# A change to a kernel

A Trainium2 kernel in raw Bass. Each change is traced through the code before it is run; then its result is given, and at the end why.

## The inputs

From the reference program:

~~~python
kernel_name = 'mk_vit_tower_d1_tok_img768_r4_f95233'
~~~

The reference program's inputs, by name, type and shape:

~~~text
x: float32 [64, 3, 96, 96]
L0_tok_proj_w: float32 [192, 768]
L0_tok_proj_b: float32 [192]
L0_tok_cls_token: float32 [1, 1, 192]
L0_tok_pos_embedding: float32 [1, 37, 192]
L0_attn_W_lin: float32 [576, 192]
L0_attn_b_lin: float32 [576]
L0_attn_conv_w: float32 [576, 1, 3]
L0_attn_conv_b: float32 [576]
L0_attn_W_out: float32 [192, 192]
L0_attn_b_out: float32 [192]
L0_attn_h_param: float32 [2, 192, 512]
L0_attn_win_b: float32 [1, 192, 1]
L0_attn_alphas: float32 [1, 192, 1]
L0_attn_Bmat: float32 [2, 1, 192, 1]
L0_ffn_weights_in: float32 [21, 192]
L0_ffn_weights_out: float32 [21, 192]
~~~

## The kernel

This version passes the check below. Parts that the changes do not touch are left out, as marked.

~~~python
from contextlib import ExitStack
import numpy as np
import concourse.bass as bass
from concourse import mybir
F32 = mybir.dt.float32
ALU = mybir.AluOpType
ACT = mybir.ActivationFunctionType
AX_X = mybir.AxisListType.X
IMAGES = 64
CHANNELS_IN, SIDE, PATCH = 3, 96, 16
PATCHES = (SIDE // PATCH) ** 2
SEQ = PATCHES + 1
POS = 40
TILE_IMAGES = 3
ROWS = TILE_IMAGES * POS
TILES = -(-IMAGES // TILE_IMAGES)
SLOTS = TILES * TILE_IMAGES
D = 192
KDIM = CHANNELS_IN * PATCH * PATCH
KCH = KDIM // 128
GROUPS = 3
DG = D // GROUPS
ORDERS = 2
ZC = (ORDERS + 1) * D
ZCH = [(c, min(128, ZC - c)) for c in range(0, ZC, 128)]
EPS = 1e-5
MAXLEN = 512
NODES = 21
TREE = 31
BATCH = 4
# ... lines 31 to 38 stand in the diff
            return ctx.enter_context(nc.sbuf_tensor(name, shape, F32))
        def sem(name):
            return ctx.enter_context(nc.semaphore(name))
        bank = [ctx.enter_context(nc.psum_tensor(f"bank{i}", [128, 512], F32)) for i in range(8)]
        ident_sb = sb("ident_sb", [128, 128])
        groupsum_sb = sb("groupsum_sb", [ROWS, ROWS])
        wproj_sb = sb("wproj_sb", [128, KCH, D])
        posb_sb = sb("posb_sb", [ROWS, 2, D])
        pos_sb = sb("pos_sb", [ROWS, D])
# ... lines 48 to 54 stand in the diff
        tconst_sb = sb("tconst_sb", [ROWS, 3, POS])
        neghalf = sb("neghalf", [ROWS, BATCH])
        xbuf = sb("xbuf", [128, BATCH, KCH * ROWS])
        h = sb("h", [ROWS, TILES, D])
        u = sb("u", [ROWS, 2 * BATCH, D])
        stats = sb("stats", [ROWS, 2, 6])
        mv = sb("mv", [ROWS, TILES, 2])
        vareps = sb("vareps", [ROWS, BATCH])
# ... lines 63 to 69 stand in the diff
        stage = sb("stage", [ROWS, BATCH, GROUPS, ORDERS + 1, DG])
        X3 = sb("X3", [ROWS, SLOTS, ORDERS + 1, DG])
        toep = [sb(f"toep{i}", [ROWS, DG, ROWS]) for i in range(ORDERS)]
        filt1 = sb("filt1", [ROWS, DG, POS])
        prep = toep[1][:, :, :].rearrange("p a b -> p (a b)").rearrange("p (n a b) -> p n a b", n=3, b=POS)
        hfilt, env = prep[:, 0:2], prep[:, 2]
# ... lines 76 to 84 stand in the diff
        def part(n):
            used[0] += n
            return tflat[:, used[0] - n:used[0]]
        act_ = [part(len(ts) * NODES).rearrange("p (t n) -> p t n", n=NODES) for ts in HALVES]
        sgn = [part(len(ts) * 15).rearrange("p (t n) -> p t n", n=15) for ts in HALVES]
        reach = [part(len(ts) * (TREE + 1)).rearrange("p (t n) -> p t n", n=TREE + 1) for ts in HALVES]
        coef = [part(len(ts) * (TREE + 1)).rearrange("p (t n) -> p t n", n=TREE + 1) for ts in HALVES]
        q = [part(len(ts) * 8).rearrange("p (t n) -> p t n", n=8) for ts in HALVES]
        last = [part(len(ts) * 6).rearrange("p (t n) -> p t n", n=6) for ts in HALVES]
        sums = [part(len(ts) * 2).rearrange("p (t n) -> p t n", n=2) for ts in HALVES]
# ... lines 95 to 100 stand in the diff
        ones_ready = sem("ones_ready")
        pos_ready = sem("pos_ready")
        tok_ready = sem("tok_ready")
        h_ready = sem("h_ready")
        st_ready = sem("st_ready")
        mv_ready = sem("mv_ready")
        ve_ready = sem("ve_ready")
        rstd_ready = sem("rstd_ready")
        u_ready = sem("u_ready")
        uT_ready = sem("uT_ready")
        uT_copied = sem("uT_copied")
        z_ready = sem("z_ready")
        tap2_ready = sem("tap2_ready")
        tap1_ready = sem("tap1_ready")
        zc_ready = sem("zc_ready")
        xs_ready = sem("xs_ready")
        v_ready = sem("v_ready")
        max_ready = sem("max_ready")
        exp_ready = sem("exp_ready")
        rsum_ready = sem("rsum_ready")
        gate_ready = sem("gate_ready")
        vtok_ready = sem("vtok_ready")
        moved = [sem(f"moved{k}") for k in range(2)]
        env_raw = sem("env_raw")
        env_exp = sem("env_exp")
        filt_step = sem("filt_step")
        norm_sum = sem("norm_sum")
        norm_all = sem("norm_all")
        norm_fix = sem("norm_fix")
        rnorm_ready = sem("rnorm_ready")
        toep_zero = sem("toep_zero")
        toep_in = [sem(f"toep_in{i}") for i in range(ORDERS)]
# ... lines 133 to 135 left out
        wout_ready = sem("wout_ready")
        vT_ready = sem("vT_ready")
        vT_copied = sem("vT_copied")
        o_ready = sem("o_ready")
# ... lines 140 to 143 left out
        rstd2_ready = sem("rstd2_ready")
        n2_ready = sem("n2_ready")
        n2T_ready = sem("n2T_ready")
        n2T_copied = sem("n2T_copied")
# ... lines 148 to 153 left out
        ffn_ready = sem("ffn_ready")
        out_ready = sem("out_ready")
        stored = sem("stored")
# ... lines 157 to 163 stand in the diff
            sp.dma_start(wproj_sb[:, :, :], wproj).then_inc(w_first, 16)
            def load(t):
                if t >= BATCH:
                    sp.wait_ge(tok_ready, t - BATCH + 1)
# ... lines 168 to 188 stand in the diff
                t0, s0 = 2 * p, (2 * p) % BATCH
                for j in range(TILE_IMAGES):
                    for g in range(GROUPS):
                        sp.dma_start(
                            X3[g * POS:(g + 1) * POS, TILE_IMAGES * t0 + j:TILE_IMAGES * (t0 + 1) + j + 1:TILE_IMAGES]
                            .rearrange("p b a d -> p b (a d)"),
                            stage[j * POS:(j + 1) * POS, s0:s0 + 2, g].rearrange("p t a d -> p t (a d)"),
                        ).then_inc(moved[p % 2], 16)
            def place(i):
                sp.wait_ge(filt_step, 9)
                sp.wait_ge(toep_zero, i + 1)
                src = hfilt[:, 0] if i == 0 else filt1[:, :, :]
# ... lines 201 to 214 stand in the diff
                sp.dma_start(out[:, 2 * p:2 * p + 2, :], h[:, 2 * p:2 * p + 2, :]).then_inc(stored, 16)
            sp.wait_ge(stored, 16 * len(PAIRS))
# ... lines 217 to 223 stand in the diff
                return nc.gpsimd.tensor_tensor(o, a, b, ALU.add)
            full = [ROWS, DG, POS]
            def over_pos(ap):
# ... lines 227 to 230 left out
            mult(env, over_pos(hpar_sb[:, 0]), over_ch(tconst_sb[:, 0])).then_inc(env_raw, 1)
            nc.gpsimd.memset(toep[0][:, :, :], 0.0).then_inc(toep_zero, 1)
            def rsqrt(g, var, mv_sem, ve_sem, out_sem):
                ts = STEPS[g]
                pool.wait_ge(mv_sem, ts[-1] + 1)
                nc.gpsimd.tensor_scalar(vareps[:, 0:len(ts)], mv[:, ts[0]:ts[-1] + 1, 1], EPS, None, ALU.add).then_inc(ve_sem, 1)
                pool.wait_ge(ve_sem, g + 1)
                nc.gpsimd.tensor_tensor(rstd[:, ts[0]:ts[-1] + 1], vareps[:, 0:len(ts)], neghalf[:, 0:len(ts)],
                                        ALU.pow).then_inc(out_sem, 1)
            pool.wait_ge(const_ready, 2)
# ... lines 241 to 243 left out
            add(env, env, over_pos(hpar_sb[:, 1])).then_inc(filt_step, 1)
            pool.wait_ge(filt_step, 1)
            mult(hfilt[:, 0], hfilt[:, 0], env).then_inc(filt_step, 1)
            mult(hfilt[:, 1], hfilt[:, 1], env).then_inc(filt_step, 1)
            def softmax_scale(t):
                pool.wait_ge(exp_ready, 2 * t + 2)
                pool.wait_ge(rsum_ready, t + 1)
                for i in range(ORDERS):
                    s = stage[:, t % BATCH, :, i, :]
                    ins = nc.gpsimd.tensor_scalar(s, s, rsum[:, t, i:i + 1], None, ALU.mult)
                ins.then_inc(gate_ready, 1)
            for g in range(len(STEPS)):
# ... lines 256 to 259 left out
                if g == 1:
                    pool.wait_ge(rnorm_ready, 1)
                    mult(hfilt[:, 0], hfilt[:, 0], over_ch(rnorm[:, 0])).then_inc(filt_step, 1)
                    mult(hfilt[:, 1], hfilt[:, 1], over_ch(rnorm[:, 1])).then_inc(filt_step, 1)
                if g == 2:
                    mult(env, over_pos(hpar_sb[:, 2]), over_ch(tconst_sb[:, 2])).then_inc(filt_step, 1)
                    pool.wait_ge(filt_step, 6)
                    add(hfilt[:, 0], hfilt[:, 0], env).then_inc(filt_step, 1)
                    pool.wait_ge(filt_step, 7)
                    mult(env, over_pos(hpar_sb[:, 3]), over_ch(tconst_sb[:, 2])).then_inc(filt_step, 1)
                    pool.wait_ge(filt_step, 8)
                    add(filt1[:, :, :], hfilt[:, 1], env).then_inc(filt_step, 1)
            pool.wait_ge(toep_in[0], 16 * GROUPS)
            pool.wait_ge(filt_step, 9)
# ... lines 274 to 277 left out
        def _(act):
            def evac_T(src, pair, ready, copied, dstA, dstB):
                act.wait_ge(ready, pair + 1)
                c = (2 * pair % BATCH) * ROWS
                nc.scalar.copy(dstA[:, c:c + 2 * ROWS], src[0:128, 0:2 * ROWS]).then_inc(copied, 1)
# ... lines 283 to 323 stand in the diff
            def gelu(k):
                act.wait_ge(logit_ready, k + 1)
                n = len(HALVES[k])
                nc.scalar.activation(act_[k], bank[3 if k == 0 else 6][0:ROWS, 0:n * NODES].rearrange("p (t n) -> p t n", n=NODES),
                                     ACT.Gelu).then_inc(gelu_ready, 1)
            def c_evac(g):
                act.wait_ge(cT_ready, g + 1)
                if g:
                    act.wait_ge(ffn_ready, 2 * g)
                n = len(STEPS[g]) * ROWS
                nc.scalar.copy(coefT[:, 0:n], bank[7][0:NODES, 0:n]).then_inc(cT_copied, 1)
            for g in range(len(STEPS)):
                for t in STEPS[g]:
# ... lines 337 to 351 stand in the diff
                return nc.vector.tensor_tensor(o, a, b, op)
            nc.vector.memset(uTB[64:65, :], 1.0).then_inc(ones_ready, 1)
            dve.wait_ge(w_first, 32)
            tt(pos_sb[:, :], posb_sb[:, 0], posb_sb[:, 1], ALU.add).then_inc(pos_ready, 1)
            dve.wait_ge(pos_ready, 1)
            def moments(t, h_sem, st_sem, mv_sem):
                dve.wait_ge(h_sem, t + 1)
# ... lines 359 to 425 stand in the diff
                    dve.wait_ge(y_ready, n + 1)
                    gate = X3[:, 0:IMAGES, i, k * BLK:(k + 1) * BLK].rearrange("p b d -> p d b")
                    v = X3[:, 0:IMAGES, ORDERS, k * BLK:(k + 1) * BLK].rearrange("p b d -> p d b")
                    y = bank[[0, 1, 4, 5][n % 4]][0:ROWS, :].rearrange("p (d b) -> p d b", d=BLK)
                    tt(ytmp[n % 2], y, gate, ALU.mult).then_inc(gated, 1)
                    dve.wait_ge(gated, n + 1)
                    tt(v, v, ytmp[n % 2], ALU.add).then_inc(v_added, 1)
                    n += 1
            def residual(ts):
                for t in ts:
                    dve.wait_ge(o_ready, t + 1)
                    tt(h[:, t], bank[4 + t % 2][0:ROWS, 0:D], h[:, t], ALU.add).then_inc(h2_ready, 1)
                    moments(t, h2_ready, st2_ready, mv2_ready)
            steps = [0]
            def link(ins):
                ins.then_inc(tree, 1)
                steps[0] += 1
                dve.wait_ge(tree, steps[0])
            def walk(k):
                ts = HALVES[k]
                a, s, r, c, qq = act_[k], sgn[k], reach[k], coef[k], q[k]
                dve.wait_ge(gelu_ready, k + 1)
                logits = bank[3 if k == 0 else 6][0:ROWS, 0:len(ts) * NODES].rearrange("p (t n) -> p t n", n=NODES)
                link(nc.vector.tensor_scalar(s, logits[:, :, 0:15], 0.0, None, ALU.is_gt))
                nc.vector.tensor_copy(r[:, :, 2:3], s[:, :, 0:1])
                nc.vector.tensor_scalar(r[:, :, 1:2], s[:, :, 0:1], -1.0, 1.0, ALU.mult, ALU.add)
                link(tt(c[:, :, 2:3], a[:, :, 0:1], s[:, :, 0:1], ALU.mult))
                link(tt(c[:, :, 1:2], a[:, :, 0:1], c[:, :, 2:3], ALU.subtract))
                for lo, hi in ((1, 3), (3, 7), (7, 15)):
                    w = hi - lo
                    right = slice(2 * lo + 2, 2 * hi + 1, 2)
                    left = slice(2 * lo + 1, 2 * hi, 2)
                    tt(r[:, :, right], r[:, :, lo:hi], s[:, :, lo:hi], ALU.mult)
                    link(tt(qq[:, :, 0:w], r[:, :, lo:hi], a[:, :, lo:hi], ALU.mult))
                    tt(r[:, :, left], r[:, :, lo:hi], r[:, :, right], ALU.subtract)
                    link(tt(c[:, :, right], qq[:, :, 0:w], s[:, :, lo:hi], ALU.mult))
                    link(tt(c[:, :, left], qq[:, :, 0:w], c[:, :, right], ALU.subtract))
                nl = NODES - 1
                nc.vector.tensor_reduce(sums[k][:, :, 0:1], c[:, :, nl:TREE], AX_X, ALU.add)
                link(nc.vector.tensor_reduce(sums[k][:, :, 1:2], r[:, :, nl:TREE], AX_X, ALU.add))
                link(nc.vector.tensor_copy(r[:, :, nl:nl + 1], sums[k][:, :, 1:2]))
                link(tt(last[k], r[:, :, 15:NODES], a[:, :, 15:NODES], ALU.mult))
                link(nc.vector.tensor_reduce(sums[k][:, :, 1:2], last[k], AX_X, ALU.add))
                link(tt(sums[k][:, :, 0:1], sums[k][:, :, 0:1], sums[k][:, :, 1:2], ALU.add))
# ... lines 470 to 557 stand in the diff
                n_pairs = len([p for p in range(len(PAIRS)) if p % 2 == k])
                pe.wait_ge(moved[k], 16 * MOVES * n_pairs)
            n = 0
            for i in range(ORDERS):
                pe.wait_ge(toep_in[i], 16 * GROUPS)
                for k in range(NBLK):
# ... lines 564 to 567 left out
                    for j in range(BLK):
                        d = k * BLK + j
                        ins = mm(bank[[0, 1, 4, 5][n % 4]][0:ROWS, j * IMAGES:(j + 1) * IMAGES], toep[i][:, d, :],
                                 X3[:, 0:IMAGES, ORDERS, d], start=True, stop=True)
# ... lines 572 to 610 stand in the diff
                for n_, t in enumerate(ts):
                    ins = nc.tensor.transpose(bank[7][0:NODES, n_ * ROWS:(n_ + 1) * ROWS],
                                              coef[half][:, t - HALVES[half][0], 0:NODES], ident_sb[0:ROWS, 0:ROWS])
                ins.then_inc(cT_ready, 1)
# ... lines 615 to 624 stand in the diff
                    ins.then_inc(ffn_ready, 1)
            for g, ts in enumerate(STEPS):
                for t in ts:
                    v_turn(t)
                    if t:
                        project(t - 1)
                if g == len(STEPS) - 1:
# ... lines 632 to 641 stand in the diff
    a = {k: np.asarray(v) for k, v in i.items()}
    side = SIDE // PATCH
    f = np.float32
# ... lines 645 to 647 left out
    xT = x.reshape(TILES, ROWS, KCH, 128).transpose(0, 3, 2, 1).reshape(TILES, 128, KCH * ROWS)
    wproj = a["L0_tok_proj_w"].T.reshape(KCH, 128, D).transpose(1, 0, 2)
    posb = np.zeros((TILE_IMAGES, POS, 2, D), f)
# ... lines 651 to 653 left out
    wl = a["L0_attn_W_lin"].T
    wlinB = np.zeros((65, ZC), f)
    wlinB[:64], wlinB[64] = wl[128:], a["L0_attn_b_lin"]
# ... lines 657 to 665 stand in the diff
    unused = np.ones((GROUPS, POS, POS), f)
    diag = np.zeros((GROUPS, POS, POS), f)
    t = (np.arange(MAXLEN, dtype=f) / f(MAXLEN - 1)).astype(f)
# ... lines 669 to 673 left out
    tconst = np.stack([tau, unused, diag], 2).reshape(ROWS, 3, POS)
    hpar = np.zeros((GROUPS, POS, 4, DG), f)
# ... lines 676 to 678 left out
        hpar[:, :, 2 + o] = a["L0_attn_Bmat"][o].reshape(GROUPS, 1, DG)
    groupsum = np.tile(np.eye(POS, dtype=f), (GROUPS, GROUPS))
    wi = np.zeros((256, NODES), f)
# ... lines 682 to 688 stand in the diff
    from concourse.bass_utils import run_bass_kernel_spmd
    nc = bacc.Bacc("TRN2", target_bir_lowering=False, num_devices=1)
    arrays, args = {}, []
# ... lines 692 to 698 left out
    rows = r.results[0]["out_rows"].reshape(TILE_IMAGES, POS, TILES, D).transpose(2, 0, 1, 3)
    return rows.reshape(SLOTS, POS, D)[:IMAGES, :SEQ]
~~~

## The check

Each version is built for the chip and then run in the instruction-level simulator with its race detector on. The run must end, and the outputs must be finite and agree with the reference within bounds. A version can fail by a data race, a semaphore race, a deadlock, NaN or inf, wrong values, a read of memory that it has not written, or a refusal by the build. The simulator fills memory that was never written with NaN and refuses most reads of bytes that still belong to an earlier tile.

## Change 1, to the kernel above

~~~diff
--- before.py
+++ after.py
@@ -31,8 +31,9 @@
 STEPS = [list(range(t, min(t + BATCH, TILES))) for t in range(0, TILES, BATCH)]
 BLK = 8
 NBLK = DG // BLK
-HALVES = [STEPS[0] + STEPS[1] + STEPS[2], STEPS[3] + STEPS[4] + STEPS[5]]
-def build(nc, xT, wproj, posb, wlinA, wlinB, convw, wout, hraw, hpar, tconst, ident, groupsum, wffi, wffo, out):
+LATE = 4
+HALVES = [sum(STEPS[:LATE], []), sum(STEPS[LATE:], [])]
+def build(nc, xT, wproj, posb, wlinA, wlinB, convw, woutA, woutB, hraw, hpar, tconst, ident, groupsum, wffi, wffo, out):
     ctx = ExitStack()
     with ctx:
         def sb(name, shape):
@@ -48,7 +49,8 @@
         wlinA_sb = sb("wlinA_sb", [128, ZC])
         wlinB_sb = sb("wlinB_sb", [65, ZC])
         convw_sb = sb("convw_sb", [128, len(ZCH), 4])
-        wout_sb = sb("wout_sb", [65, GROUPS, D])
+        woutA_sb = sb("woutA_sb", [128, D])
+        woutB_sb = sb("woutB_sb", [65, D])
         wffi_sb = sb("wffi_sb", [128, 2, NODES])
         wffo_sb = sb("wffo_sb", [NODES, D])
         hpar_sb = sb("hpar_sb", [ROWS, 4, DG])
@@ -63,7 +65,7 @@
         rstd = sb("rstd", [ROWS, TILES])
         uTA = sb("uTA", [128, BATCH * ROWS])
         uTB = sb("uTB", [65, BATCH * ROWS])
-        zc = sb("zc", [128, len(ZCH), BATCH * ROWS])
+        zc = sb("zc", [128, 2, len(ZCH), BATCH * ROWS])
         nmax = sb("nmax", [ROWS, TILES, ORDERS])
         esum = sb("esum", [ROWS, TILES, ORDERS])
         rsum = sb("rsum", [ROWS, TILES, ORDERS])
@@ -76,9 +78,10 @@
         norm = sb("norm", [ROWS, ORDERS, POS])
         rnorm = sb("rnorm", [ROWS, ORDERS, POS])
         xflat = xbuf[:, :, :].rearrange("p a b -> p (a b)")
-        zflat = zc[:, :, :].rearrange("p a b -> p (a b)")
+        zflat = zc[:, 0].rearrange("p a b -> p (a b)")
         ytmp = [zflat[0:ROWS, k * 512:(k + 1) * 512].rearrange("p (a b) -> p a b", a=BLK) for k in range(2)]
-        VT = [xflat[0:65, k * 360:(k + 1) * 360] for k in range(2)]
+        vTA = [xflat[:, k * ROWS:(k + 1) * ROWS] for k in range(2)]
+        vTB = [xflat[0:65, (2 + k) * ROWS:(3 + k) * ROWS] for k in range(2)]
         n2TA, n2TB = uTA, uTB
         tflat = toep[0][:, :, :].rearrange("p a b -> p (a b)")
         used = [0]
@@ -95,6 +98,7 @@
         coefT = toep[1][:, :, :].rearrange("p a b -> p (a b)")[0:NODES, 0:BATCH * ROWS]
         w_first = sem("w_first")
         w_rest = sem("w_rest")
+        w_late = sem("w_late")
         w_filt = sem("w_filt")
         x_in = [sem(f"x_in{k}") for k in range(BATCH)]
         const_ready = sem("const_ready")
@@ -157,7 +161,13 @@
         PAIRS = [[ts[k], ts[k + 1]] for ts in STEPS for k in range(0, len(ts), 2)]
         MOVES = GROUPS * TILE_IMAGES
         def f_bank(p):
-            return bank[3] if p < 6 else bank[p % 2]
+            return bank[(3, 0, 1, 4)[p % 4]]
+        def v_bank(t):
+            return bank[1 if t % 2 else 7]
+        def xs_bank(t):
+            return bank[3 if t % 2 else 6]
+        def tok_bank(t):
+            return bank[t % 2 if t < 2 * BATCH else 0]
         block = ctx.enter_context(nc.Block())
         @block.sync
         def _(sp):
@@ -168,21 +178,19 @@
                 sp.dma_start(xbuf[:, t % BATCH, :], xT[t]).then_inc(x_in[t % BATCH], 16)
             load(0)
             sp.dma_start(posb_sb[:, :, :], posb).then_inc(w_first, 16)
-            sp.dma_start(ident_sb[:, :], ident).then_inc(w_rest, 16)
             for t in STEPS[0][1:]:
                 load(t)
+            for dst, src in ((ident_sb[:, :], ident), (wlinA_sb[:, :], wlinA), (wlinB_sb[:, :], wlinB),
+                             (convw_sb[:, :, :], convw)):
+                sp.dma_start(dst, src).then_inc(w_rest, 16)
             sp.dma_start(hpar_sb[:, :, :], hpar).then_inc(w_filt, 16)
             sp.dma_start(tconst_sb[:, :, :], tconst).then_inc(w_filt, 16)
-            for dst, src in ((wlinA_sb[:, :], wlinA), (wlinB_sb[:, :], wlinB), (convw_sb[:, :, :], convw)):
-                sp.dma_start(dst, src).then_inc(w_rest, 16)
-            for t in STEPS[1][:1]:
+            for t in STEPS[1]:
                 load(t)
             sp.dma_start(hfilt, hraw).then_inc(w_filt, 16)
-            for dst, src in ((groupsum_sb[:, :], groupsum), (wout_sb[:, :, :], wout),
+            for dst, src in ((groupsum_sb[:, :], groupsum), (woutA_sb[:, :], woutA), (woutB_sb[:, :], woutB),
                              (wffi_sb[:, :, :], wffi), (wffo_sb[:, :], wffo)):
-                sp.dma_start(dst, src).then_inc(w_rest, 16)
-            for t in STEPS[1][1:]:
-                load(t)
+                sp.dma_start(dst, src).then_inc(w_late, 16)
             def move(p):
                 sp.wait_ge(gate_ready, 2 * p + 2)
                 sp.wait_ge(vtok_ready, 2 * p + 2)
@@ -201,14 +209,15 @@
                 for g in range(GROUPS):
                     a, b = g * POS, (g + 1) * POS
                     sp.dma_start(toep[i][a:b, :, a:b], src[a:b]).then_inc(toep_in[i], 16)
-            for g in range(len(STEPS)):
+            for g in range(len(STEPS) + 1):
                 if g + 2 < len(STEPS):
                     for t in STEPS[g + 2]:
                         load(t)
-                if g == 4:
+                if g == 5:
                     place(0)
-                for k in range(0, len(STEPS[g]), 2):
-                    move(STEPS[g][k] // 2)
+                if g:
+                    for k in range(0, len(STEPS[g - 1]), 2):
+                        move(STEPS[g - 1][k] // 2)
             place(1)
             for p in range(len(PAIRS)):
                 sp.wait_ge(out_ready, p + 1)
@@ -217,7 +226,7 @@
         @block.gpsimd
         def _(pool):
             nc.gpsimd.memset(neghalf[:, :], -0.5).then_inc(const_ready, 1)
-            nc.gpsimd.memset(zc[:, :, :], 0.0).then_inc(const_ready, 1)
+            nc.gpsimd.memset(zc[:, :, :, :], 0.0).then_inc(const_ready, 1)
             def mult(o, a, b):
                 return nc.gpsimd.tensor_tensor(o, a, b, ALU.mult)
             def add(o, a, b):
@@ -283,41 +292,47 @@
                 nc.scalar.copy(dstB[0:64, c:c + 2 * ROWS], src[0:64, 2 * ROWS:4 * ROWS]).then_inc(copied, 1)
             act.wait_ge(env_raw, 1)
             nc.scalar.activation(env, env, ACT.Exp).then_inc(env_exp, 1)
-            act.wait_ge(w_rest, 16 * 8)
+            act.wait_ge(w_rest, 16 * 4)
             act.wait_ge(const_ready, 2)
-            nz = 0
-            for g, ts in enumerate(STEPS):
-                if g:
-                    act.wait_ge(z_ready, 5 * g)
-                for p in (ts[0] // 2, ts[-1] // 2)[:len(ts) // 2]:
+            def last_tap(g, c):
+                n = len(ZCH) * g + c
+                m, imgs = ZCH[c][1], len(STEPS[g]) * TILE_IMAGES
+                act.wait_ge(z_ready, n + 1)
+                if g >= 2 and c == 0:
+                    act.wait_ge(v_ready, STEPS[g - 1][0])
+                dst = zc[0:m, g % 2, c, 0:imgs * POS].rearrange("p (b l) -> p b l", l=POS)[:, :, 0:SEQ]
+                src = bank[4 + n % 2][0:m, 0:imgs * SEQ].rearrange("p (b l) -> p b l", l=SEQ)
+                nc.scalar.activation(dst, src, ACT.Identity, bias=convw_sb[0:m, c, 3:4],
+                                     scale=convw_sb[0:m, c, 2:3]).then_inc(tap2_ready, 1)
+            def exponentials(t):
+                act.wait_ge(max_ready, t + 1)
+                if t >= BATCH:
+                    p = (t - BATCH) // 2
+                    act.wait_ge(moved[p % 2], 16 * MOVES * (p // 2 + 1))
+                for i in range(ORDERS):
+                    nc.scalar.activation(
+                        stage[:, t % BATCH, :, i, :],
+                        xs_bank(t)[0:ROWS, i * D:(i + 1) * D].rearrange("p (g d) -> p g d", g=GROUPS),
+                        ACT.Exp, bias=nmax[:, t, i:i + 1], accum_out=esum[:, t, i:i + 1]).then_inc(exp_ready, 1)
+            def u_evac(g):
+                for p in range(STEPS[g][0] // 2, STEPS[g][-1] // 2 + 1):
                     evac_T(bank[2], p, uT_ready, uT_copied, uTA, uTB)
-                imgs = len(ts) * TILE_IMAGES
-                for c, (c0, m) in enumerate(ZCH):
-                    act.wait_ge(z_ready, nz + 1)
-                    if g and c == 0:
-                        act.wait_ge(v_ready, ts[0])
-                    dst = zc[0:m, c, 0:imgs * POS].rearrange("p (b l) -> p b l", l=POS)[:, :, 0:SEQ]
-                    src = bank[4 + nz % 2][0:m, 0:imgs * SEQ].rearrange("p (b l) -> p b l", l=SEQ)
-                    nc.scalar.activation(dst, src, ACT.Identity, bias=convw_sb[0:m, c, 3:4],
-                                         scale=convw_sb[0:m, c, 2:3]).then_inc(tap2_ready, 1)
-                    nz += 1
-                for t in ts:
-                    act.wait_ge(max_ready, t + 1)
-                    if t >= BATCH:
-                        p = (t - BATCH) // 2
-                        act.wait_ge(moved[p % 2], 16 * MOVES * (p // 2 + 1))
-                    for i in range(ORDERS):
-                        nc.scalar.activation(
-                            stage[:, t % BATCH, :, i, :],
-                            bank[3 if t % 2 else 6][0:ROWS, i * D:(i + 1) * D].rearrange("p (g d) -> p g d", g=GROUPS),
-                            ACT.Exp, bias=nmax[:, t, i:i + 1], accum_out=esum[:, t, i:i + 1]).then_inc(exp_ready, 1)
+            u_evac(0)
+            for g in range(len(STEPS) + 1):
+                for c in range(len(ZCH)):
+                    if g < len(STEPS):
+                        last_tap(g, c)
+                    if g and 1 <= c <= len(STEPS[g - 1]):
+                        exponentials(STEPS[g - 1][c - 1])
+                if g + 1 < len(STEPS):
+                    u_evac(g + 1)
             def vT_evac(t):
                 act.wait_ge(vT_ready, t + 1)
                 if t >= 2:
                     act.wait_ge(o_ready, t - 1)
-                dst = VT[t % 2][0:64, :].rearrange("p (g j l) -> p j g l", g=GROUPS, j=TILE_IMAGES)
-                src = bank[t % 2][0:64, 0:3 * ROWS].rearrange("p (j g l) -> p j g l", g=GROUPS, j=TILE_IMAGES)
-                nc.scalar.copy(dst, src).then_inc(vT_copied, 1)
+                src = bank[t % 2][0:64, 0:3 * ROWS].rearrange("p (j g l) -> p g j l", g=GROUPS, j=TILE_IMAGES)
+                for g, dst in enumerate((vTA[t % 2][0:64], vTA[t % 2][64:128], vTB[t % 2][0:64])):
+                    nc.scalar.copy(dst.rearrange("p (j l) -> p j l", j=TILE_IMAGES), src[:, g]).then_inc(vT_copied, 1)
             def n2_evac(g):
                 for p in range(STEPS[g][0] // 2, STEPS[g][-1] // 2 + 1):
                     evac_T(bank[2], p, n2T_ready, n2T_copied, n2TA, n2TB)
@@ -337,15 +352,12 @@
                     vT_evac(t)
                 if g >= 1:
                     n2_evac(g - 1)
-                if g == 3:
+                if g == LATE:
                     gelu(0)
-                if g == 5:
-                    for gg in range(3):
-                        c_evac(gg)
-            n2_evac(5)
+            n2_evac(len(STEPS) - 1)
             gelu(1)
-            for gg in range(3, 6):
-                c_evac(gg)
+            for g in range(len(STEPS)):
+                c_evac(g)
         @block.vector
         def _(dve):
             def tt(o, a, b, op):
@@ -359,67 +371,83 @@
                 nc.vector.bn_stats(stats[:, t % 2], h[:, t]).then_inc(st_sem, 1)
                 dve.wait_ge(st_sem, t + 1)
                 nc.vector.bn_aggr(mv[:, t], stats[:, t % 2]).then_inc(mv_sem, 1)
-            def embed(g):
-                for t in STEPS[g]:
-                    dve.wait_ge(tok_ready, t + 1)
-                    tt(h[:, t], bank[t % 2][0:ROWS, 0:D], pos_sb[:, :], ALU.add).then_inc(h_ready, 1)
-                    moments(t, h_ready, st_ready, mv_ready)
-            def normalise(g, rstd_sem, out_sem):
-                dve.wait_ge(rstd_sem, g + 1)
-                for t in STEPS[g]:
+            def embed(t):
+                dve.wait_ge(tok_ready, t + 1)
+                tt(h[:, t], tok_bank(t)[0:ROWS, 0:D], pos_sb[:, :], ALU.add).then_inc(h_ready, 1)
+                moments(t, h_ready, st_ready, mv_ready)
+            def normalise(ts, rstd_sem, out_sem):
+                for t in ts:
+                    dve.wait_ge(rstd_sem, t // BATCH + 1)
                     nc.vector.tensor_scalar(u[:, t % (2 * BATCH)], h[:, t], mv[:, t, 0:1], rstd[:, t:t + 1],
                                             ALU.subtract, ALU.mult).then_inc(out_sem, 1)
-            embed(0)
-            normalise(0, rstd_ready, u_ready)
-            embed(1)
-            normalise(1, rstd_ready, u_ready)
-            nz = 0
-            for g, ts in enumerate(STEPS):
-                imgs = len(ts) * TILE_IMAGES
-                for c, (c0, m) in enumerate(ZCH):
-                    dst = zc[0:m, c, 0:imgs * POS].rearrange("p (b l) -> p b l", l=POS)
-                    src = bank[4 + nz % 2][0:m, 0:imgs * SEQ].rearrange("p (b l) -> p b l", l=SEQ)
-                    dve.wait_ge(tap2_ready, nz + 1)
-                    nc.vector.scalar_tensor_tensor(dst[:, :, 1:SEQ], src[:, :, 0:SEQ - 1], convw_sb[0:m, c, 1:2],
-                                                   dst[:, :, 1:SEQ], ALU.mult, ALU.add).then_inc(tap1_ready, 1)
-                    dve.wait_ge(tap1_ready, nz + 1)
-                    nc.vector.scalar_tensor_tensor(dst[:, :, 2:SEQ], src[:, :, 0:SEQ - 2], convw_sb[0:m, c, 0:1],
-                                                   dst[:, :, 2:SEQ], ALU.mult, ALU.add).then_inc(zc_ready, 1)
-                    nz += 1
-                if g + 2 < len(STEPS):
-                    embed(g + 2)
-                for t in ts:
-                    dve.wait_ge(xs_ready, t + 1)
-                    nc.vector.tensor_reduce(nmax[:, t, :],
-                                            bank[3 if t % 2 else 6][0:ROWS, 0:2 * D].rearrange("p (a d) -> p a d", a=2),
-                                            AX_X, ALU.max, negate=True).then_inc(max_ready, 1)
-                    dve.wait_ge(v_ready, t + 1)
-                    if t >= BATCH:
-                        p = (t - BATCH) // 2
-                        dve.wait_ge(moved[p % 2], 16 * MOVES * (p // 2 + 1))
-                    tt(stage[:, t % BATCH, :, ORDERS, :],
-                       bank[7][0:ROWS, 0:D].rearrange("p (g d) -> p g d", g=GROUPS),
-                       u[:, t % (2 * BATCH)].rearrange("p (g d) -> p g d", g=GROUPS), ALU.add).then_inc(vtok_ready, 1)
-                    dve.wait_ge(exp_ready, 2 * t + 2)
-                    nc.vector.reciprocal(rsum[:, t, :], esum[:, t, :]).then_inc(rsum_ready, 1)
-                if g + 2 < len(STEPS):
-                    dve.wait_ge(vtok_ready, ts[-1] + 1)
-                    normalise(g + 2, rstd_ready, u_ready)
-                if g == 0:
-                    dve.wait_ge(filt_step, 3)
-                    nc.vector.tensor_reduce(norm[:, :, :], hfilt.rearrange("p i d l -> p i l d"), AX_X, ALU.add,
-                                            apply_absolute_value=True).then_inc(norm_sum, 1)
-                if g == 1:
+            def first_taps(g, c):
+                n = len(ZCH) * g + c
+                m, imgs = ZCH[c][1], len(STEPS[g]) * TILE_IMAGES
+                dst = zc[0:m, g % 2, c, 0:imgs * POS].rearrange("p (b l) -> p b l", l=POS)
+                src = bank[4 + n % 2][0:m, 0:imgs * SEQ].rearrange("p (b l) -> p b l", l=SEQ)
+                dve.wait_ge(tap2_ready, n + 1)
+                nc.vector.scalar_tensor_tensor(dst[:, :, 1:SEQ], src[:, :, 0:SEQ - 1], convw_sb[0:m, c, 1:2],
+                                               dst[:, :, 1:SEQ], ALU.mult, ALU.add).then_inc(tap1_ready, 1)
+                dve.wait_ge(tap1_ready, n + 1)
+                nc.vector.scalar_tensor_tensor(dst[:, :, 2:SEQ], src[:, :, 0:SEQ - 2], convw_sb[0:m, c, 0:1],
+                                               dst[:, :, 2:SEQ], ALU.mult, ALU.add).then_inc(zc_ready, 1)
+            def maxima_and_v(t):
+                dve.wait_ge(xs_ready, t + 1)
+                nc.vector.tensor_reduce(nmax[:, t, :], xs_bank(t)[0:ROWS, 0:2 * D].rearrange("p (a d) -> p a d", a=2),
+                                        AX_X, ALU.max, negate=True).then_inc(max_ready, 1)
+                dve.wait_ge(v_ready, t + 1)
+                if t >= BATCH:
+                    p = (t - BATCH) // 2
+                    dve.wait_ge(moved[p % 2], 16 * MOVES * (p // 2 + 1))
+                tt(stage[:, t % BATCH, :, ORDERS, :], v_bank(t)[0:ROWS, 0:D].rearrange("p (g d) -> p g d", g=GROUPS),
+                   u[:, t % (2 * BATCH)].rearrange("p (g d) -> p g d", g=GROUPS), ALU.add).then_inc(vtok_ready, 1)
+            def inverse_sums(t):
+                dve.wait_ge(exp_ready, 2 * t + 2)
+                nc.vector.reciprocal(rsum[:, t, :], esum[:, t, :]).then_inc(rsum_ready, 1)
+            def at(g, k):
+                return STEPS[g][k:k + 1] if 0 <= g < len(STEPS) and k >= 0 else []
+            for t in STEPS[0]:
+                embed(t)
+            normalise(STEPS[0], rstd_ready, u_ready)
+            for t in STEPS[1]:
+                embed(t)
+            for g in range(len(STEPS) + 1):
+                if g == 2:
                     dve.wait_ge(norm_all, 1)
                     tt(norm[:, :, :], bank[3][0:ROWS, 2 * D:2 * D + 2 * POS].rearrange("p (i l) -> p i l", i=2),
                        tconst_sb[:, 1].unsqueeze(1).broadcast_to([ROWS, ORDERS, POS]), ALU.add).then_inc(norm_fix, 1)
                     dve.wait_ge(norm_fix, 1)
                     nc.vector.reciprocal(rnorm[:, :, :], norm[:, :, :]).then_inc(rnorm_ready, 1)
-            for g in range(GROUPS):
-                tt(wout_sb[0:DG, g, g * DG:(g + 1) * DG], wout_sb[0:DG, g, g * DG:(g + 1) * DG],
-                   ident_sb[0:DG, 0:DG], ALU.add).then_inc(wout_ready, 1)
+                for c in range(len(ZCH)):
+                    if g < len(STEPS):
+                        first_taps(g, c)
+                    for t in at(g - 1, c - 2):
+                        inverse_sums(t)
+                    for t in at(g + 1, c - 2):
+                        if t >= 2 * BATCH:
+                            dve.wait_ge(vtok_ready, t - 2 * BATCH + 1)
+                        normalise([t], rstd_ready, u_ready)
+                    for t in at(g + 2, c) if c < 3 else []:
+                        embed(t)
+                    for t in at(g - 1, c - 1):
+                        maxima_and_v(t)
+                for t in at(g + 1, 3):
+                    if t >= 2 * BATCH:
+                        dve.wait_ge(vtok_ready, t - 2 * BATCH + 1)
+                    normalise([t], rstd_ready, u_ready)
+                for t in at(g - 1, 3):
+                    inverse_sums(t)
+                for t in at(g + 2, 3):
+                    embed(t)
+                if g == 0:
+                    dve.wait_ge(filt_step, 3)
+                    nc.vector.tensor_reduce(norm[:, :, :], hfilt.rearrange("p i d l -> p i l d"), AX_X, ALU.add,
+                                            apply_absolute_value=True).then_inc(norm_sum, 1)
+            dve.wait_ge(w_late, 16 * 5)
+            tt(woutA_sb[:, 0:128], woutA_sb[:, 0:128], ident_sb[:, :], ALU.add).then_inc(wout_ready, 1)
+            tt(woutB_sb[0:64, 128:D], woutB_sb[0:64, 128:D], ident_sb[0:64, 0:64], ALU.add).then_inc(wout_ready, 1)
             for k in range(2):
-                nc.vector.memset(VT[k][64:65, :], 1.0).then_inc(wout_ready, 1)
+                nc.vector.memset(vTB[k][64:65, :], 1.0).then_inc(wout_ready, 1)
             n = 0
             for i in range(ORDERS):
                 for k in range(NBLK):
@@ -470,88 +498,101 @@
                 link(nc.vector.scalar_tensor_tensor(c[:, :, nl:nl + 1], a[:, :, nl:nl + 1], 5.0,
                                                     sums[k][:, :, 0:1], ALU.mult, ALU.add))
                 nc.vector.memset(c[:, :, 0:1], 0.0).then_inc(coef_ready, 1)
-            def finish(k):
-                for p in range(HALVES[k][0] // 2, HALVES[k][-1] // 2 + 1):
-                    dve.wait_ge(ffn_ready, p + 1)
-                    tt(h[:, 2 * p:2 * p + 2].rearrange("p t d -> p (t d)"), f_bank(p)[0:ROWS, 0:2 * D],
-                       h[:, 2 * p:2 * p + 2].rearrange("p t d -> p (t d)"), ALU.add).then_inc(out_ready, 1)
             for g in range(len(STEPS)):
                 residual(STEPS[g][:1])
                 if g >= 1:
                     if g >= 3:
                         dve.wait_ge(n2T_ready, STEPS[g - 3][-1] // 2 + 1)
-                    normalise(g - 1, rstd2_ready, n2_ready)
+                    normalise(STEPS[g - 1], rstd2_ready, n2_ready)
                 residual(STEPS[g][1:])
-                if g == 3:
-                    walk(0)
-            normalise(5, rstd2_ready, n2_ready)
-            finish(0)
+            normalise(STEPS[-1], rstd2_ready, n2_ready)
+            walk(0)
             walk(1)
-            finish(1)
+            for p in range(len(PAIRS)):
+                dve.wait_ge(ffn_ready, p + 1)
+                tt(h[:, 2 * p:2 * p + 2].rearrange("p t d -> p (t d)"), f_bank(p)[0:ROWS, 0:2 * D],
+                   h[:, 2 * p:2 * p + 2].rearrange("p t d -> p (t d)"), ALU.add).then_inc(out_ready, 1)
         @block.tensor
         def _(pe):
             mm = nc.tensor.matmul
-            def embed(g):
-                for t in STEPS[g]:
-                    pe.wait_ge(x_in[t % BATCH], 16 * (t // BATCH + 1))
-                    if t >= 2:
-                        pe.wait_ge(h_ready, t - 1)
-                    for c in range(KCH):
-                        ins = mm(bank[t % 2][0:ROWS, 0:D], xbuf[:, t % BATCH, c * ROWS:(c + 1) * ROWS],
-                                 wproj_sb[:, c, :], start=(c == 0), stop=(c == KCH - 1))
-                    ins.then_inc(tok_ready, 1)
-            def turn(g, src_sem, ready, copied):
-                for p in range(STEPS[g][0] // 2, STEPS[g][-1] // 2 + 1):
-                    pe.wait_ge(src_sem, 2 * p + 2)
-                    if p:
-                        pe.wait_ge(copied, 2 * p)
-                    for k in range(2):
-                        s = u[:, (2 * p + k) % (2 * BATCH), :]
-                        nc.tensor.transpose(bank[2][0:128, k * ROWS:(k + 1) * ROWS], s[:, 0:128], ident_sb[0:ROWS, 0:ROWS])
-                    for k in range(2):
-                        s = u[:, (2 * p + k) % (2 * BATCH), :]
-                        ins = nc.tensor.transpose(bank[2][0:64, (2 + k) * ROWS:(3 + k) * ROWS], s[:, 128:D],
-                                                  ident_sb[0:ROWS, 0:ROWS])
-                    ins.then_inc(ready, 1)
+            def embed(t):
+                pe.wait_ge(x_in[t % BATCH], 16 * (t // BATCH + 1))
+                if t >= 2 * BATCH:
+                    pe.wait_ge(h_ready, t)
+                elif t >= 2:
+                    pe.wait_ge(h_ready, t - 1)
+                for c in range(KCH):
+                    ins = mm(tok_bank(t)[0:ROWS, 0:D], xbuf[:, t % BATCH, c * ROWS:(c + 1) * ROWS],
+                             wproj_sb[:, c, :], start=(c == 0), stop=(c == KCH - 1))
+                ins.then_inc(tok_ready, 1)
+            def turn(p, src_sem, ready, copied):
+                pe.wait_ge(src_sem, 2 * p + 2)
+                if p:
+                    pe.wait_ge(copied, 2 * p)
+                for k in range(2):
+                    s = u[:, (2 * p + k) % (2 * BATCH), :]
+                    nc.tensor.transpose(bank[2][0:128, k * ROWS:(k + 1) * ROWS], s[:, 0:128], ident_sb[0:ROWS, 0:ROWS])
+                for k in range(2):
+                    s = u[:, (2 * p + k) % (2 * BATCH), :]
+                    ins = nc.tensor.transpose(bank[2][0:64, (2 + k) * ROWS:(3 + k) * ROWS], s[:, 128:D],
+                                              ident_sb[0:ROWS, 0:ROWS])
+                ins.then_inc(ready, 1)
+            def in_project(g, c):
+                n = len(ZCH) * g + c
+                (c0, m), imgs = ZCH[c], len(STEPS[g]) * TILE_IMAGES
+                pe.wait_ge(uT_copied, STEPS[g][-1] + 1)
+                if n >= 2:
+                    pe.wait_ge(zc_ready, n - 1)
+                dst = bank[4 + n % 2][0:m, 0:imgs * SEQ].rearrange("p (b l) -> p b l", l=SEQ)
+                for w, src, rows, a in ((wlinA_sb, uTA, 128, True), (wlinB_sb, uTB, 65, False)):
+                    rhs = src[0:rows, 0:imgs * POS].rearrange("p (b l) -> p b l", l=POS)[:, :, 0:SEQ]
+                    ins = mm(dst, w[0:rows, c0:c0 + m], rhs, start=a, stop=not a)
+                ins.then_inc(z_ready, 1)
+            def turn_back(t):
+                g = t // BATCH
+                pe.wait_ge(zc_ready, len(ZCH) * (g + 1))
+                if t >= 2:
+                    pe.wait_ge(exp_ready, 2 * (t - 1))
+                    pe.wait_ge(vtok_ready, t - 1)
+                if t == BATCH + 1:
+                    pe.wait_ge(norm_fix, 1)
+                cols = slice((t % BATCH) * ROWS, (t % BATCH + 1) * ROWS)
+                for c in range(3):
+                    ins = nc.tensor.transpose(xs_bank(t)[0:ROWS, c * 128:(c + 1) * 128], zc[:, g % 2, c, cols], ident_sb[:, :])
+                ins.then_inc(xs_ready, 1)
+                nc.tensor.transpose(v_bank(t)[0:ROWS, 0:128], zc[:, g % 2, 3, cols], ident_sb[:, :])
+                nc.tensor.transpose(v_bank(t)[0:ROWS, 128:D], zc[0:64, g % 2, 4, cols],
+                                    ident_sb[0:64, 0:64]).then_inc(v_ready, 1)
+            def at(g, k):
+                return STEPS[g][k:k + 1] if 0 <= g < len(STEPS) and k >= 0 else []
             pe.wait_ge(w_first, 32)
-            embed(0)
-            embed(1)
-            pe.wait_ge(w_rest, 16 * 8)
+            for t in STEPS[0]:
+                embed(t)
+            for t in STEPS[1]:
+                embed(t)
+            pe.wait_ge(w_rest, 16 * 4)
             pe.wait_ge(const_ready, 2)
             pe.wait_ge(ones_ready, 1)
-            nz = 0
-            for g, ts in enumerate(STEPS):
-                turn(g, u_ready, uT_ready, uT_copied)
-                imgs = len(ts) * TILE_IMAGES
-                pe.wait_ge(uT_copied, ts[-1] + 1)
-                for c, (c0, m) in enumerate(ZCH):
-                    if nz >= 2:
-                        pe.wait_ge(zc_ready, nz - 1)
-                    dst = bank[4 + nz % 2][0:m, 0:imgs * SEQ].rearrange("p (b l) -> p b l", l=SEQ)
-                    for w, src, rows, a in ((wlinA_sb, uTA, 128, True), (wlinB_sb, uTB, 65, False)):
-                        rhs = src[0:rows, 0:imgs * POS].rearrange("p (b l) -> p b l", l=POS)[:, :, 0:SEQ]
-                        ins = mm(dst, w[0:rows, c0:c0 + m], rhs, start=a, stop=not a)
-                    ins.then_inc(z_ready, 1)
-                    nz += 1
-                if g + 2 < len(STEPS):
-                    embed(g + 2)
-                pe.wait_ge(zc_ready, nz)
-                for t in ts:
-                    b = bank[3 if t % 2 else 6]
-                    if t >= 2:
-                        pe.wait_ge(exp_ready, 2 * (t - 1))
-                    cols = slice((t % BATCH) * ROWS, (t % BATCH + 1) * ROWS)
-                    for c in range(3):
-                        ins = nc.tensor.transpose(b[0:ROWS, c * 128:(c + 1) * 128], zc[:, c, cols], ident_sb[:, :])
-                    ins.then_inc(xs_ready, 1)
-                    if t >= 1:
-                        pe.wait_ge(vtok_ready, t)
-                    nc.tensor.transpose(bank[7][0:ROWS, 0:128], zc[:, 3, cols], ident_sb[:, :])
-                    nc.tensor.transpose(bank[7][0:ROWS, 128:D], zc[0:64, 4, cols],
-                                        ident_sb[0:64, 0:64]).then_inc(v_ready, 1)
-                if g == 0:
+            for p in range(2):
+                turn(p, u_ready, uT_ready, uT_copied)
+            for g in range(len(STEPS) + 1):
+                for c in range(len(ZCH)):
+                    if g < len(STEPS):
+                        in_project(g, c)
+                    for t in at(g - 1, c - 1):
+                        turn_back(t)
+                    for t in at(g + 2, c) if c < 3 else []:
+                        embed(t)
+                for t in at(g + 1, 0):
+                    turn(t // 2, u_ready, uT_ready, uT_copied)
+                for t in at(g + 2, 3):
+                    embed(t)
+                for t in at(g + 1, 2):
+                    turn(t // 2, u_ready, uT_ready, uT_copied)
+                if g == 1:
                     pe.wait_ge(norm_sum, 1)
-                    pe.wait_ge(exp_ready, 2 * len(ts))
+                    pe.wait_ge(w_late, 16 * 5)
+                    pe.wait_ge(exp_ready, 2 * BATCH)
                     mm(bank[3][0:ROWS, 2 * D:2 * D + 2 * POS], groupsum_sb[:, :],
                        norm[:, :, :].rearrange("p i l -> p (i l)"), start=True, stop=True).then_inc(norm_all, 1)
             for k in range(2):
@@ -572,39 +613,36 @@
                     ins.then_inc(y_ready, 1)
                     n += 1
             pe.wait_ge(v_added, n)
-            pe.wait_ge(wout_ready, 5)
+            pe.wait_ge(wout_ready, 4)
             def v_turn(t):
                 if t >= 2:
-                    pe.wait_ge(vT_copied, t - 1)
+                    pe.wait_ge(vT_copied, 3 * (t - 1))
                 for j in range(TILE_IMAGES):
                     ins = nc.tensor.transpose(bank[t % 2][0:64, j * ROWS:(j + 1) * ROWS],
                                               X3[:, TILE_IMAGES * t + j, ORDERS, :], ident_sb[0:ROWS, 0:ROWS])
                 ins.then_inc(vT_ready, 1)
             def project(t):
-                pe.wait_ge(vT_copied, t + 1)
+                pe.wait_ge(vT_copied, 3 * (t + 1))
                 if t >= 2:
                     pe.wait_ge(h2_ready, t - 1)
-                for g in range(GROUPS):
-                    rows = 65 if g == 0 else 64
-                    w = VT[t % 2][0:rows, g * ROWS:(g + 1) * ROWS]
-                    ins = mm(bank[4 + t % 2][0:ROWS, 0:D], w, wout_sb[0:rows, g, :],
-                             start=(g == 0), stop=(g == GROUPS - 1))
-                ins.then_inc(o_ready, 1)
+                mm(bank[4 + t % 2][0:ROWS, 0:D], vTA[t % 2], woutA_sb[:, :], start=True, stop=False)
+                mm(bank[4 + t % 2][0:ROWS, 0:D], vTB[t % 2], woutB_sb[:, :], start=False, stop=True).then_inc(o_ready, 1)
             def logits(g):
-                turn(g, n2_ready, n2T_ready, n2T_copied)
+                for p in range(STEPS[g][0] // 2, STEPS[g][-1] // 2 + 1):
+                    turn(p, n2_ready, n2T_ready, n2T_copied)
                 pe.wait_ge(n2T_copied, STEPS[g][-1] + 1)
-                half = 0 if g < 3 else 1
+                half = 0 if g < LATE else 1
                 for t in STEPS[g]:
                     o = (t - HALVES[half][0]) * NODES
                     dst = bank[3 if half == 0 else 6][0:ROWS, o:o + NODES]
                     c = (t % BATCH) * ROWS
                     mm(dst, n2TA[:, c:c + ROWS], wffi_sb[:, 0, :], start=True, stop=False)
                     ins = mm(dst, n2TB[0:64, c:c + ROWS], wffi_sb[0:64, 1, :], start=False, stop=True)
-                if g in (2, 5):
+                if g in (LATE - 1, len(STEPS) - 1):
                     ins.then_inc(logit_ready, 1)
             def tree_out(g):
                 ts = STEPS[g]
-                half = 0 if g < 3 else 1
+                half = 0 if g < LATE else 1
                 pe.wait_ge(coef_ready, half + 1)
                 if g:
                     pe.wait_ge(cT_copied, g)
@@ -615,10 +653,8 @@
                 pe.wait_ge(cT_copied, g + 1)
                 for k in range(0, len(ts), 2):
                     p = ts[k] // 2
-                    if p < 6 and p:
-                        pe.wait_ge(out_ready, p)
-                    if p >= 8:
-                        pe.wait_ge(out_ready, p - 1)
+                    if p >= 4:
+                        pe.wait_ge(out_ready, p - 3)
                     for m in range(2):
                         ins = mm(f_bank(p)[0:ROWS, m * D:(m + 1) * D], coefT[:, (k + m) * ROWS:(k + m + 1) * ROWS],
                                  wffo_sb[:, :], start=True, stop=True)
@@ -632,10 +668,8 @@
                     project(TILES - 1)
                 if g >= 1:
                     logits(g - 1)
-            for g in range(3):
-                tree_out(g)
-            logits(5)
-            for g in range(3, len(STEPS)):
+            logits(len(STEPS) - 1)
+            for g in range(len(STEPS)):
                 tree_out(g)
 _SHAPE_OUT = [ROWS, TILES, D]
 def _laid_out(i):
@@ -657,9 +691,9 @@
     cw = np.zeros((len(ZCH) * 128, 4), f)
     cw[:ZC, 0:3], cw[:ZC, 3] = a["L0_attn_conv_w"][:, 0], a["L0_attn_conv_b"]
     convw = cw.reshape(len(ZCH), 128, 4).transpose(1, 0, 2)
-    wout = np.zeros((65, GROUPS, D), f)
-    wout[:64] = a["L0_attn_W_out"].T.reshape(GROUPS, DG, D).transpose(1, 0, 2)
-    wout[64, 0] = a["L0_attn_b_out"]
+    wo = a["L0_attn_W_out"].T
+    woutB = np.zeros((65, D), f)
+    woutB[:64], woutB[64] = wo[128:], a["L0_attn_b_out"]
     hraw = np.zeros((GROUPS, POS, ORDERS, DG, POS), f)
     hp = a["L0_attn_h_param"][:, :, :SEQ].reshape(ORDERS, GROUPS, DG, SEQ).transpose(1, 0, 2, 3)
     tau = np.zeros((GROUPS, POS, POS), f)
@@ -682,7 +716,7 @@
     wi[:D] = a["L0_ffn_weights_in"].T
     wffi = wi.reshape(2, 128, NODES).transpose(1, 0, 2)
     return dict(xT=xT, wproj=wproj, posb=posb.reshape(ROWS, 2, D), wlinA=wl[:128], wlinB=wlinB, convw=convw,
-                wout=wout, hraw=hraw.reshape(ROWS, ORDERS, DG, POS), hpar=hpar.reshape(ROWS, 4, DG), tconst=tconst,
+                woutA=wo[:128], woutB=woutB, hraw=hraw.reshape(ROWS, ORDERS, DG, POS), hpar=hpar.reshape(ROWS, 4, DG), tconst=tconst,
                 ident=np.eye(128, dtype=f), groupsum=groupsum, wffi=wffi, wffo=a["L0_ffn_weights_out"])
 def kernel(**inputs):
     import concourse.bacc as bacc
~~~

### Trace

1. The diff, hunk by hunk.
 - `LATE = 4`: `HALVES` becomes 16 + 6 tiles. `build` takes `woutA, woutB`.
 - `woutA_sb [128, D]` and `woutB_sb [65, D]` replace `wout_sb`.
 - `zc` gains a slot axis of 2.
 - `zflat` becomes slot 0. `vTA`/`vTB` replace `VT` inside `xbuf`.
 - Semaphore `w_late` is added.
 - Bank maps change: `f_bank` (3,0,1,4), `v_bank` (7/1), `xs_bank` (6/3), `tok_bank` (0/1, then 0).
 - SP: load order, `w_rest`/`w_late` split, moves one step later, `place(0)` at g == 5.
 - Pool: the memset covers both slots.
 - ACT: `last_tap` and `exponentials` interleave. `u_evac` moves to the step's end, `vT_evac` makes three copies, and `gelu`/`c_evac` move.
 - DVE: interleaved pipeline, new `wout` additions, walks and finish at the end.
 - PE: matching pipeline, two-matmul `project`, reordered `tree_out`.
 - Host: `woutA`, `woutB`.

2. Space. Constants and weights up to `tconst_sb`/`neghalf` come to 16,584 bytes per partition. `xbuf` 11,520, `h` 16,896, `u` 6,144, small statistics 328, `uTA`+`uTB` 3,840, `zc` 2*5*480*4 = 19,200, softmax statistics 528, `stage` 9,216, `X3` 50,688, `toep` 61,440, `filt1` 10,240, norms 640. The total is 207,264. The Trainium skill's SBUF page gives about 208 KiB usable, 212,992. It fits with about 5,500 bytes left, enough for small alignment pads.

3. Weight semaphores. `w_rest` now has four DMAs (ident, wlinA, wlinB, convw), and ACT and PE wait `16 * 4`. `w_late` has five, and PE (before groupsum) and DVE (before `woutA_sb`) wait `16 * 5`. Both waits are the full total, so partial increments cannot meet them. DVE reads convw only after `tap2_ready`, which ACT raises after `w_rest`. Closed.

4. `zc` slots. Can `last_tap(2,0)` overwrite slot 0 while step 0 is still being transposed? It waits `v_ready >= STEPS[1][0]` = 4, all four tiles of step 0. The v transposes follow the x transposes in the PE's program order, and matmuls complete in that order. For g = 5 the wait is 16, which covers step 3. Padding columns stay zero from the memset of both slots. Closed.

5. `uTA`/`uTB`. The wait `z_ready, 5 * g` is removed. `u_evac(g + 1)` now comes after `last_tap(g, 4)`, which waits `z_ready >= 5g + 5`, so every `in_project` of step g has finished. PE also issues `turn` for step g+1 after those matmuls. `uT_copied` gains two per pair, and `STEPS[g][-1] + 1` gives 4, 8, …, 22. Closed.

6. PSUM in the pipeline.
 - `in_project` n waits `zc_ready >= n - 1`, so banks 4/5 are free of chunk n-2.
 - `turn_back(t)` waits `exp_ready >= 2(t-1)` and `vtok_ready >= t-1`, so tile t-2 has left `xs_bank` and `v_bank`.
 - Bank 1 moves from odd tokens to v. `embed(8)` waits `h_ready >= 8`, so token 7 was read before `turn_back(1)`.
 - From t = 8, bank 0 waits `h_ready >= t`.
 - The norm matmul writes bank 3 after `exp_ready >= 8`. Tile 5, the next user of bank 3, waits `norm_fix`, after DVE's read. No collision.

7. Does the interleaving deadlock? Middle trip g = 2:
 - PE c=0 runs `in_project` 10 and embeds tile 16. c=1 runs 11, `turn_back(4)` and embed 17. c=2 runs 12, `turn_back(5)` and embed 18. c=3 and c=4 run 13, 14 and `turn_back(6)`, `(7)`.
 - ACT takes tap c, then the exponentials of tile 4 + c - 1.
 - DVE takes the first taps, the inverse sums of the previous tile, a normalise of step 3, an embed, then the maxima.
 - `inverse_sums(4)` at c=2 follows taps whose ACT instruction comes after exp(4).
 - `turn_back(6)` needs exp(4), which ACT issues at c=1.
 - PE's `turn` of step 3 needs `u_ready` 14, from normalises at c=2 and c=3, then 16 from the last one after c=4. No cycle among these three.
 - At g = 6 only tiles 20 and 21 remain: `turn_back` at c=1,2, exponentials at c=1,2, inverse sums at c=2,3. The queues agree.

8. Pool side. DVE normalises step g+1 at c=2 of trip g, before `inverse_sums` of step g-1 is complete. This needs Pool to have run `rsqrt(g+1)` without first finishing the softmax of step g-1. The lines that order `rsqrt` and `softmax_scale` (256-259) are left out. With `rsqrt(g+2)` ahead of softmax(g), it fits: `mv_ready` is complete at the end of DVE trip g, and the previous softmax also. The other order would stop. The printed lines show no cycle. The `rnorm_ready` wait at Pool g == 1 is met by DVE at the start of trip 2, from `norm_all` at the end of PE trip 1.

9. SP. At SP index g the loads of step g+2 wait tokens of step g+1, which PE embedded in trip g-1. Then come the moves of step g-1. Exponentials of step g-1 in trip g need moves of step g-2, issued at SP index g-1. `place(0)` at index 5 waits `filt_step` 9, which Pool reaches at its g == 2. Each `moved[k]` is waited at its exact total before the stage slot's reuse. Closed.

10. `u` reuse. `normalise([t])` for t >= 8 waits `vtok_ready >= t - 7`, which is tile t-8. Its maxima come at c = k+1, its normalise at c = k+2, or after c = 4 for k = 3. The wait is always already issued. In the second phase, tile 20 overwrites tile 12's slot. DVE has `o_ready` 22, and PE issued that project after `logits(3)`. Closed.

11. Output projection. `src[:, g]` is `[64, 3, 40]`. It goes to partitions 0:64 and 64:128 of `vTA` and 0:64 of `vTB`. Is an output starting at partition 64 with an input at 0 a problem? Both start on quadrant boundaries, dim 0 steps one row, and the Trainium skill's Vector page judges input and output quadrants separately; for ScalarE it does not say. Channels (g d) match `wo[:128]` and `wo[128:]`. Identity goes on both diagonals, and bias row 64 meets the memset ones. `wout_ready` reaches 2 + 2 = 4. `vT_copied` counts three per tile: `3 * (t - 1)` for bank reuse, `3 * (t + 1)` for the project. `vTA`/`vTB` lie in `xbuf` slot 0, whose last reader, embed 20, precedes `vT_ready`, and DVE's memset follows `tok_ready` 22.

12. Tree tail. Half 0 uses 16 * 21 = 336 columns of bank 3, half 1 uses 126 of bank 6. `logit_ready` fires at g = 3 and 5. PE reaches `logits(3)` in its trip 4, where ACT waits `gelu(0)`. The parts of `tflat` need 22 * 116 = 2,552 of 7,680 columns. PE runs `logits(5)` before any `tree_out`, so `gelu(1)` and `walk(1)` can proceed. `f_bank(4)` waits `out_ready` 1, the reader of p = 0; in general `p - 3` covers p-4. Bank 3's logits were read before `coef_ready` 1. `coefT` reuse waits `ffn_ready` 2g. Closed.

13. `ytmp` in `zc` slot 0 spans 1,024 of 2,400 columns. DVE writes it after `v_ready` 22, so step 4's transposes are over. Values and bounds hold.

14. Weighing. No fault was found in the printed lines. The riskiest access is the refill of a `zc` slot, closed by `act.wait_ge(v_ready, STEPS[g - 1][0])`. The remaining doubt is a deadlock through the unseen Pool order. The forecast is a pass.

Verdict before the run: it passes the check (chance of passing: 83 in 100).

### Result

The version passed the check.

## Why change 1 passed

A near version deadlocked:

~~~text
DeadlockException: Deadlock detected!
simulate(): machine quiescent with 42 timeline(s) still parked — deadlock:
  core 0 I-1793: parked on SemWait { wait: SyncWait { sync_type: semaphore, id: 112, ant_name: Some("h_ready"), wait_mode: sem_ge_imm, wait_value: Some(14), wait_reg: None }, receive_overhead_ns: 29 }
  core 0 I-286: parked on SemWait { wait: SyncWait { sync_type: semaphore, id: 127, ant_name: Some("exp_ready"), wait_mode: sem_ge_imm, wait_value: Some(2), wait_reg: None }, receive_overhead_ns: 8 }
[cut]
~~~

From that version to this one:

~~~diff
--- before.py
+++ after.py
@@ -424,9 +424,8 @@
                     for t in at(g - 1, c - 2):
                         inverse_sums(t)
-                    for t in at(g + 1, c - 1):
+                    for t in at(g + 1, c - 2):
                         if t >= 2 * BATCH:
                             dve.wait_ge(vtok_ready, t - 2 * BATCH + 1)
-                        if c < len(ZCH) - 1:
-                            normalise([t], rstd_ready, u_ready)
+                        normalise([t], rstd_ready, u_ready)
                     for t in at(g + 2, c) if c < 3 else []:
                         embed(t)
~~~

The place most easily broken is the reuse of a `u` slot by `normalise` on the vector queue. `u` has eight slots, so tile t overwrites tile t-8, which `maxima_and_v(t - 8)` still reads. The guard is `dve.wait_ge(vtok_ready, t - 2 * BATCH + 1)`, and its increment comes from the same vector queue. It holds only because `at(g + 1, c - 2)` places tile k of a step at c = k+2, after `maxima_and_v` at c = k+1. Tile k = 3 comes after the c loop.

The near version used `at(g + 1, c - 1)`. At g = 1, c = 1, t = 8 it waits for `vtok_ready` 1, while `maxima_and_v(0)`, which supplies it, stands later in the same iteration. The vector queue waits for itself.

The message fits, though the vector engine's own line is not among those printed. Embeds up to tile 12 give `h_ready` 13, so the tensor queue's `embed(14)` parks at 14. `max_ready` never reaches 1, so `exp_ready` stays 0; the wait for 2 is likely Pool's `softmax_scale(0)`. The deciding rule, that a wait must follow its own queue's increment, comes from the code. A chip was not run.

The trace in hindsight. The forecast was right. Step 10 decided it: "Its maxima come at c = k+1, its normalise at c = k+2" is exactly the order whose loss stopped the near version. The recount gives 207,264 bytes with about 5,500 left, 22 * 116 = 2,552 columns, and `h_ready`, `vtok_ready` and `u_ready` values as stated. Step 8 rested on left-out Pool lines for the order of `rsqrt` and `softmax_scale`; the completed run settles that this order does not stop the machine. Step 11 left the ScalarE move from partition 0 to 64 open; the simulator accepted it, which settles nothing about the chip.

To carry over. When a loop is software-pipelined on one in-order queue, check that every wait whose increment comes from that same queue stands after the incrementing instruction, at the first trip where the wait becomes active.
